# Layer 3: deeper buffer rings and per-slot semaphores for gathers, loads and scatters, with a later destination scatter

A Trainium2 kernel in raw Bass, reviewed for correctness before it was run.

## The reference

~~~python
import numpy as np
import jax
import jax.numpy as jnp
def _softmax(x, axis=-1):
    return jax.nn.softmax(x, axis=axis)
def _gelu(x):
    return jax.nn.gelu(x, approximate=True)
def _silu(x):
    return jax.nn.silu(x)
def _sigmoid(x):
    return jax.nn.sigmoid(x)
def _layernorm(x, axis=-1, eps=1e-05):
    m = jnp.mean(x, axis=axis, keepdims=True)
    v = jnp.var(x, axis=axis, keepdims=True)
    return (x - m) / jnp.sqrt(v + eps)
def _scatter_add(tgt, idx, src, axis=0):
    return tgt.at[idx].add(src)
def _segment_sum(src, seg, n):
    return jax.ops.segment_sum(src, seg, n)
kernel_name = 'mk_gnn_resnorm_d4_gnn_r64_86caaf'
def setup_inputs(seed: int=0):
    np.random.seed(seed)
    _w = jnp.asarray
    def _rec_inputs():
        import jax
        import jax.numpy as jnp
        _gk = jax.random.key(seed)
        x = -0.0003713 + 1 * jax.random.normal(jax.random.fold_in(_gk, 1), (100000, 128), jnp.float32)
        src = jax.random.randint(jax.random.fold_in(_gk, 2), (25000,), 0, 100000, jnp.int32)
        dst = jnp.minimum((100000 * jax.random.uniform(jax.random.fold_in(_gk, 3), (25000,)) ** 2.0).astype(jnp.int32), 99999)
        _o = jnp.argsort(dst, stable=True)
        src = src[_o]
        dst = dst[_o]
        edge_weight = jax.random.uniform(jax.random.fold_in(_gk, 13), (25000,), jnp.float32, 0.0, 1)
        return (x, src, dst, edge_weight)
    x, src, dst, edge_weight = _rec_inputs()
    def _L0_gnn_setup():
        import jax, jax.numpy as jnp
        import numpy as np
        N_NODES = 100000
        N_EDGES = 50000
        D_IN = 128
        D_OUT = 128
        key = jax.random.key(seed)
        k1, k2, k3, k4, k5, k6 = jax.random.split(key, 6)
        x = jax.random.normal(k1, (N_NODES, D_IN), dtype=jnp.float32)
        edge_row = jax.random.randint(k2, (N_EDGES,), 0, N_NODES)
        edge_col = jax.random.randint(k3, (N_EDGES,), 0, N_NODES)
        edge_vals = jax.random.uniform(k4, (N_EDGES,), dtype=jnp.float32)
        stdv = 1.0 / np.sqrt(D_OUT)
        weight = jax.random.uniform(k5, (D_IN, D_OUT), dtype=jnp.float32, minval=-stdv, maxval=stdv)
        bias_param = jax.random.uniform(k6, (D_OUT,), dtype=jnp.float32, minval=-stdv, maxval=stdv)
        return {'x': x, 'edge_row': edge_row, 'edge_col': edge_col, 'edge_vals': edge_vals, 'weight': weight, 'bias_param': bias_param}
    _L0_gnn_all = _L0_gnn_setup()
    _L0_gnn_in = {k: v for k, v in _L0_gnn_all.items() if k in ('weight', 'bias_param')}
    del _L0_gnn_all
    def _L1_gnn_setup():
        import jax, jax.numpy as jnp
        import numpy as np
        N = 100000
        E = 9375
        D_IN = 128
        D_OUT = 128
        K = 2
        ALPHA = 0.5
        key = jax.random.key(seed)
        k1, k2, k3, k4 = jax.random.split(key, 4)
        x = jax.random.normal(k1, (N, D_IN), dtype=jnp.float32)
        edge_index = jax.random.randint(k2, (2, E), 0, N, dtype=jnp.int64)
        W = jax.random.normal(k3, (D_OUT, D_IN), dtype=jnp.float32) * (1.0 / np.sqrt(D_IN))
        b = jax.random.normal(k4, (D_OUT,), dtype=jnp.float32) * 0.01
        return {'x': x, 'edge_index': edge_index, 'W': W, 'b': b}
    _L1_gnn_all = _L1_gnn_setup()
    _L1_gnn_in = {k: v for k, v in _L1_gnn_all.items() if k in ('W', 'b')}
    del _L1_gnn_all
    def _L2_gnn_setup():
        import jax, jax.numpy as jnp
        import numpy as np
        N, E, F = (50000, 12500, 128)
        DELTA = 1.0
        EPS = 1e-05
        def _pna_forward(x, edge_index, W_pre, b_pre, W_post, b_post, W_lin, b_lin):
            src, dst = (edge_index[0], edge_index[1])
            n = x.shape[0]
            h = jnp.concatenate([x[dst], x[src]], axis=-1)
            m = h @ W_pre.T + b_pre
            deg = jax.ops.segment_sum(jnp.ones((m.shape[0],), m.dtype), dst, num_segments=n)
            deg_c = jnp.maximum(deg, 1.0)[:, None]
            has_edge = (deg > 0)[:, None]
            mx = jax.ops.segment_max(m, dst, num_segments=n)
            mx = jnp.where(has_edge, mx, 0.0)
            mn = jax.ops.segment_min(m, dst, num_segments=n)
            mn = jnp.where(has_edge, mn, 0.0)
            s1 = jax.ops.segment_sum(m, dst, num_segments=n)
            s2 = jax.ops.segment_sum(m * m, dst, num_segments=n)
            mean = s1 / deg_c
            var = s2 / deg_c - mean * mean
            std = jnp.sqrt(jax.nn.relu(var) + EPS)
            agg = jnp.concatenate([mx, mn, mean, std], axis=-1)
            log_deg = jnp.log(deg_c + 1.0)
            amp = log_deg / DELTA
            att = DELTA / log_deg
            scaled = jnp.concatenate([agg, agg * amp, agg * att], axis=-1)
            out = jnp.concatenate([x, scaled], axis=-1) @ W_post.T + b_post
            return out @ W_lin.T + b_lin
        key = jax.random.key(seed)
        ks = jax.random.split(key, 6)
        x = jax.random.normal(ks[0], (N, F), dtype=jnp.float32)
        edge_index = jax.random.randint(ks[1], (2, E), 0, N, dtype=jnp.int32)
        W_pre = jax.random.normal(ks[2], (F, 2 * F), dtype=jnp.float32) * (2 * F) ** (-0.5)
        b_pre = jnp.zeros((F,), jnp.float32)
        W_post = jax.random.normal(ks[3], (F, 13 * F), dtype=jnp.float32) * (13 * F) ** (-0.5)
        b_post = jnp.zeros((F,), jnp.float32)
        W_lin = jax.random.normal(ks[4], (F, F), dtype=jnp.float32) * F ** (-0.5)
        b_lin = jnp.zeros((F,), jnp.float32)
        return {'x': x, 'edge_index': edge_index, 'W_pre': W_pre, 'b_pre': b_pre, 'W_post': W_post, 'b_post': b_post, 'W_lin': W_lin, 'b_lin': b_lin}
    _L2_gnn_all = _L2_gnn_setup()
    _L2_gnn_in = {k: v for k, v in _L2_gnn_all.items() if k in ('W_pre', 'b_pre', 'W_post', 'b_post', 'W_lin', 'b_lin')}
    del _L2_gnn_all
    def _L3_gnn_setup():
        import jax, jax.numpy as jnp
        import numpy as np
        N_NODES = 100000
        N_EDGES = 25000
        D_IN = 128
        D_OUT = 128
        key = jax.random.key(seed)
        k1, k2, k3, k4 = jax.random.split(key, 4)
        x = jax.random.normal(k1, (N_NODES, D_IN), dtype=jnp.float32)
        edge_index = jax.random.randint(k2, (2, N_EDGES), 0, N_NODES, dtype=jnp.int64)
        scale = 1.0 / np.sqrt(D_IN)
        W_l = jax.random.normal(k3, (D_OUT, D_IN), dtype=jnp.float32) * scale
        W_r = jax.random.normal(k4, (D_OUT, D_IN), dtype=jnp.float32) * scale
        b = jnp.zeros((D_OUT,), dtype=jnp.float32)
        return {'x': x, 'edge_index': edge_index, 'W_l': W_l, 'W_r': W_r, 'b': b}
    _L3_gnn_all = _L3_gnn_setup()
    _L3_gnn_in = {k: v for k, v in _L3_gnn_all.items() if k in ('W_l', 'W_r', 'b')}
    del _L3_gnn_all
    return {'x': x, 'src': src, 'dst': dst, 'edge_weight': edge_weight, 'L0_gnn_weight': _L0_gnn_in['weight'], 'L0_gnn_bias_param': _L0_gnn_in['bias_param'], 'L1_gnn_W': _L1_gnn_in['W'], 'L1_gnn_b': _L1_gnn_in['b'], 'L2_gnn_W_pre': _L2_gnn_in['W_pre'], 'L2_gnn_b_pre': _L2_gnn_in['b_pre'], 'L2_gnn_W_post': _L2_gnn_in['W_post'], 'L2_gnn_b_post': _L2_gnn_in['b_post'], 'L2_gnn_W_lin': _L2_gnn_in['W_lin'], 'L2_gnn_b_lin': _L2_gnn_in['b_lin'], 'L3_gnn_W_l': _L3_gnn_in['W_l'], 'L3_gnn_W_r': _L3_gnn_in['W_r'], 'L3_gnn_b': _L3_gnn_in['b']}
def reference(x, src, dst, edge_weight, L0_gnn_weight, L0_gnn_bias_param, L1_gnn_W, L1_gnn_b, L2_gnn_W_pre, L2_gnn_b_pre, L2_gnn_W_post, L2_gnn_b_post, L2_gnn_W_lin, L2_gnn_b_lin, L3_gnn_W_l, L3_gnn_W_r, L3_gnn_b):
    import jax
    import jax.numpy as jnp
    def _L0_gnn_ref(x, edge_row, edge_col, edge_vals, weight, bias_param):
        import jax, jax.numpy as jnp
        import numpy as np
        N_NODES = 100000
        N_EDGES = 50000
        D_IN = 128
        D_OUT = 128
        support = x @ weight
        messages = edge_vals[:, None] * support[edge_col]
        output = jax.ops.segment_sum(messages, edge_row, num_segments=N_NODES)
        return output + bias_param
    def _L1_gnn_ref(x, edge_index, W, b):
        import jax, jax.numpy as jnp
        import numpy as np
        N = 100000
        E = 9375
        D_IN = 128
        D_OUT = 128
        K = 2
        ALPHA = 0.5
        n = x.shape[0]
        loops = jnp.tile(jnp.arange(n, dtype=edge_index.dtype)[None, :], (2, 1))
        ei = jnp.concatenate([edge_index, loops], axis=1)
        row, col = (ei[0], ei[1])
        deg = jnp.zeros((n,), dtype=x.dtype).at[col].add(1.0)
        deg_inv_left = jnp.where(deg > 0, deg ** (-ALPHA), 0.0)
        deg_inv_right = jnp.where(deg > 0, deg ** (ALPHA - 1.0), 0.0)
        edge_weight = (deg_inv_left[row] * deg_inv_right[col])[:, None]
        for _ in range(K):
            x = jnp.zeros_like(x).at[row].add(edge_weight * x[col])
        return x @ W.T + b
    def _L2_gnn_ref(x, edge_index, W_pre, b_pre, W_post, b_post, W_lin, b_lin):
        import jax, jax.numpy as jnp
        import numpy as np
        N, E, F = (50000, 12500, 128)
        DELTA = 1.0
        EPS = 1e-05
        def _pna_forward(x, edge_index, W_pre, b_pre, W_post, b_post, W_lin, b_lin):
            src, dst = (edge_index[0], edge_index[1])
            n = x.shape[0]
            h = jnp.concatenate([x[dst], x[src]], axis=-1)
            m = h @ W_pre.T + b_pre
            deg = jax.ops.segment_sum(jnp.ones((m.shape[0],), m.dtype), dst, num_segments=n)
            deg_c = jnp.maximum(deg, 1.0)[:, None]
            has_edge = (deg > 0)[:, None]
            mx = jax.ops.segment_max(m, dst, num_segments=n)
            mx = jnp.where(has_edge, mx, 0.0)
            mn = jax.ops.segment_min(m, dst, num_segments=n)
            mn = jnp.where(has_edge, mn, 0.0)
            s1 = jax.ops.segment_sum(m, dst, num_segments=n)
            s2 = jax.ops.segment_sum(m * m, dst, num_segments=n)
            mean = s1 / deg_c
            var = s2 / deg_c - mean * mean
            std = jnp.sqrt(jax.nn.relu(var) + EPS)
            agg = jnp.concatenate([mx, mn, mean, std], axis=-1)
            log_deg = jnp.log(deg_c + 1.0)
            amp = log_deg / DELTA
            att = DELTA / log_deg
            scaled = jnp.concatenate([agg, agg * amp, agg * att], axis=-1)
            out = jnp.concatenate([x, scaled], axis=-1) @ W_post.T + b_post
            return out @ W_lin.T + b_lin
        return _pna_forward(x, edge_index, W_pre, b_pre, W_post, b_post, W_lin, b_lin)
    def _L3_gnn_ref(x, edge_index, W_l, W_r, b):
        import jax, jax.numpy as jnp
        import numpy as np
        N_NODES = 100000
        N_EDGES = 25000
        D_IN = 128
        D_OUT = 128
        src = edge_index[0]
        dst = edge_index[1]
        n = x.shape[0]
        agg = jax.ops.segment_sum(x[src], dst, num_segments=n)
        cnt = jax.ops.segment_sum(jnp.ones_like(src, dtype=x.dtype), dst, num_segments=n)
        mean = agg / jnp.maximum(cnt, 1.0)[:, None]
        out = jnp.einsum('nd,od->no', mean, W_l) + b + jnp.einsum('nd,od->no', x, W_r)
        return jax.nn.relu(out)
    edge_index = jnp.stack([src, dst])
    x = _layernorm(x + _L0_gnn_ref(x, src, dst, edge_weight, L0_gnn_weight, L0_gnn_bias_param), axis=-1)
    x = _layernorm(x + _L1_gnn_ref(x, edge_index, L1_gnn_W, L1_gnn_b), axis=-1)
    x = _layernorm(x + _L2_gnn_ref(x, edge_index, L2_gnn_W_pre, L2_gnn_b_pre, L2_gnn_W_post, L2_gnn_b_post, L2_gnn_W_lin, L2_gnn_b_lin), axis=-1)
    x = _layernorm(x + _L3_gnn_ref(x, edge_index, L3_gnn_W_l, L3_gnn_W_r, L3_gnn_b), axis=-1)
    return x
_drawn_inputs = setup_inputs
def setup_inputs(seed=0):
    import zlib
    import numpy as np
    out = dict(_drawn_inputs(seed))
    spreads = {'L2_gnn_b_pre': (0.0, 0.305),
     'L2_gnn_b_post': (0.0, 0.1),
     'L2_gnn_b_lin': (0.0, 0.1),
     'L3_gnn_b': (0.0, 0.1)}
    factors = {'L1_gnn_b': 6.589}
    for name, (base, spread) in spreads.items():
        noise = np.random.default_rng([zlib.crc32(name.encode()), seed]).standard_normal(out[name].shape)
        drawn = base * np.exp(spread * noise) if base else spread * noise
        out[name] = jnp.asarray(drawn.astype(out[name].dtype))
    for name, factor in factors.items():
        out[name] = (out[name] * factor).astype(out[name].dtype)
    return out
~~~

## The kernel before

This version passed the check below.

Parts that the change does not touch are left out, as marked.

~~~python
from contextlib import ExitStack
from functools import partial
import concourse.bass as bass
from concourse import mybir
ALU = mybir.AluOpType
ACT = mybir.ActivationFunctionType
F32 = mybir.dt.float32
F16 = mybir.dt.float16
BF16 = mybir.dt.bfloat16
I32 = mybir.dt.int32
P = 128
D = 128
EPS = 1e-5
LN2 = 0.6931471805599453
BIG = 3.0e38
N = 100000
E = 25000
T = 4
STEP = T * P
NSTEP = -(-E // STEP)
SLOTS = NSTEP * STEP
TILES = SLOTS // P
FAR = 1 << 20
LO_BITS = 8
LO = 1 << LO_BITS
HI_PARTS = 4
HI_ROWS = -(-(N + 1) // (LO * HI_PARTS))
HI = HI_PARTS * HI_ROWS
ROWS = HI * LO
WIDE = D + 4
DINV, COUNT, SRC_END, DST_END = 0, 1, 2, 3
COLS = 256
LISTED = P * COLS
ID_BITS = 15
HALFWAY = 50000.5
FLOOR = 8192
SWEEP = -(-N // STEP)
B_0, B_LOC, B_ALONE, B_2, B_3, B_ONE, BIASES = 0, D, 3 * D, 5 * D, 6 * D, 7 * D, 8 * D
def wait(eng, sem, count):
    if count > 0:
        eng.wait_ge(sem, count)
def stepped(steps, stages):
    for place in range(steps + max(lag for lag, _ in stages)):
        for lag, body in stages:
# ... lines 45 to 57 left out
SORT_OPS, TO_LB, TO_LA = counts_of_sort()
def gnn_kernel(nc, x_t, x_wide, keys, edges, w0, b0, w1, b1, w_pre, b_pre, w_post, b_post,
               w_lin, b_lin, w_l, w_r, b3, out):
    with ExitStack() as ctx:
        def sb(name, shape, dt=F32):
            return ctx.enter_context(nc.sbuf_tensor(name, shape, dt))
        def dram(name, shape, dt=F32):
            return nc.dram_tensor(name, shape, dt, kind="Internal").ap()
# ... lines 66 to 79 left out
        bank = [ctx.enter_context(nc.psum_tensor(f"bank{i}", [P, 512], F32)) for i in range(4)]
        double = [ctx.enter_context(nc.psum_tensor(f"double{i}", [P, 1024], F32)) for i in range(2)]
# ... lines 82 to 125 left out
        def over_tiles(a):
            return a.rearrange("p (t d) -> p t d", t=1).broadcast_to([a.shape[0], T, a.shape[1]])
        def by_slot(table, j, half=0):
            return table[half * SLOTS + j * STEP:half * SLOTS + (j + 1) * STEP, :]\
                .rearrange("(t p) d -> p t d", p=P)
        def to_all(line, j):
            return line[j * STEP:(j + 1) * STEP].rearrange("(a s) -> a s", a=1).broadcast_to([P, STEP])
        def of_step(listed, j):
            return listed[:, T * j:T * (j + 1)]
        def gather(pool, to, table, idx, done, bound):
            return pool.indirect_dma_start(
                out=to, out_offset=None, in_=table, in_offset=bass.IndirectOffsetOnAxis(ap=idx, axis=0),
                bounds_check=bound, oob_is_err=False).then_inc(done, 16)
        def scatter(pool, table, idx, rows, done, bound):
            return pool.indirect_dma_start(
                out=table, out_offset=bass.IndirectOffsetOnAxis(ap=idx, axis=0), in_=rows, in_offset=None,
                bounds_check=bound, oob_is_err=False).then_inc(done, 16)
        def phase(build, *args):
            sems, memory = [], ExitStack()
            def sem(name):
                sems.append(nc.alloc_semaphore(f"{name}_{len(sems)}_{nc.next_id()}"))
                return sems[-1]
            def room(name, shape, dt=F32):
                return memory.enter_context(nc.sbuf_tensor(f"{name}_{nc.next_id()}", shape, dt))
# ... lines 150 to 160 left out
        def prepare(block, sem, room):
# ... lines 162 to 265 left out
            FIELDS = ((0, 0), (0, LO_BITS), (1, 0), (1, LO_BITS))
            WIDTHS = (LO, HI, LO, HI)
            AT = (0, LO, LO + HI, 2 * LO + HI)
# ... lines 269 to 306 left out
            def _(pool):
# ... lines 308 to 325 left out
                pool.wait_ge(constants, 2)
                pool.tensor_tensor(center[:], ident[:], mean_of[:], ALU.subtract).then_inc(constants2, 1)
                pool.wait_ge(bias_made, 1)
                pool.wait_ge(cols_in, 16 * 8)
# ... lines 330 to 343 left out
            def _(act):
                act.wait_ge(turned, 1)
                act.copy(turned_w[:, 0:4], four(bank[0][:]))
                act.copy(turned_w[:, 4:8], four(bank[1][:])).then_inc(turned_out, 1)
# ... lines 348 to 386 left out
            def _(pe):
# ... lines 388 to 394 left out
                pe.matmul(bank[1][:, 2 * D:3 * D], ident[:], center[:], start=False, stop=True)
                pe.matmul(bank[1][:, 3 * D:4 * D], w1_raw[:], center[:], start=True, stop=True).then_inc(turned, 1)
                pe.wait_ge(turned_out, 1)
                pe.wait_ge(cols_in, 16 * 8)
# ... lines 399 to 852 left out
        def norm_shift(dve, ln, j):
            norm_rstd(dve, ln, j)
            wait(dve, ln.rstd, j + 1)
            dve.scalar_tensor_tensor(out=ln.shift_sb[:, j % 2], in0=ln.moments_sb[:, j % 2, :, 0], scalar=-1.0,
                                     in1=ln.rstd_sb[:, j % 2], op0=ALU.mult, op1=ALU.mult).then_inc(ln.shift, 1)
        def norm_rows(act, ln, j, rows, to):
            wait(act, ln.shift, j + 1)
            for t in range(T):
                last = act.activation(to[:, t], rows[:, t], ACT.Identity, scale=ln.rstd_sb[:, j % 2, t:t + 1],
                                      bias=ln.shift_sb[:, j % 2, t:t + 1])
            return last
        def steps_of(side):
            return (NSTEP - side + 3) // 4
        def layer_0(block, sem, room):
# ... lines 867 to 940 left out
            def _(sp):
# ... lines 942 to 945 left out
                def store(j):
                    par = j % 2
                    wait(sp, uv_made, j + 1)
                    sp.dma_start(by_slot(u_all, j), u_out[:, par]).then_inc(stored_u[par], 16)
                    sp.dma_start(by_slot(u_all, j, 1), loc_u_out[:, par]).then_inc(stored_u[par], 16)
                    sp.dma_start(by_slot(v_all, j, 1), loc_v_out[:, par]).then_inc(stored_u[par], 16)
                    wait(sp, base_made, j + 1)
                    sp.dma_start(by_slot(base_slots, j), base_out[:, par]).then_inc(stored_base[par], 16)
                def store_y1(j):
                    par = j % 2
                    wait(sp, y1_made, j + 1)
                    sp.dma_start(by_slot(y1_all, j, 1), loc_y1_out[:, par]).then_inc(stored_y1[par], 16)
                stepped(NSTEP, [(0, load), (0, partial(dn.load, sp)), (3, store), (4, store_y1),
                                (3, partial(dn.store, sp))])
# ... lines 960 to 966 left out
            def _(pe):
                def turn(j):
                    wait(pe, gathered[j % 4], 128 * (j // 4 + 1))
                    wait(pe, copied, j)
                    for t in range(T):
                        mm = pe.transpose(turn_bank[:, t * P:(t + 1) * P], xd[:, j % 4, t, 0:D], ident[:])
                    mm.then_inc(turned, 1)
                def locate(j):
                    wait(pe, copied, j + 1)
# ... lines 976 to 996 left out
            def _(act):
                def copy(j):
                    wait(act, turned, j + 1)
                    wait(act, located, j - 1)
                    wait(act, weighted, j - 1)
# ... lines 1002 to 1124 left out
        def hop_1(block, sem, room):
# ... lines 1126 to 1157 left out
            def _(pool):
# ... lines 1159 to 1162 left out
                def gather_u(j):
                    wait(pool, turned, j - 3)
                    for t in range(T):
                        tile = T * j + t
# ... lines 1167 to 1176 left out
            def _(sp):
                def load(j):
                    wait(sp, turned, j - 3)
                    sp.dma_start(own_u[:, j % 4], by_slot(u_all, j)).then_inc(own_in[j % 4], 16)
                    wait(sp, scanned, j - 1)
                    sp.dma_start(keep_row[:, j % 2], to_all(keep_line[0], j)).then_inc(keep_in[j % 2], 16)
                def store(j):
                    wait(sp, v_made, j + 1)
                    sp.dma_start(by_slot(v_all, j), v_out[:, j % 4]).then_inc(stored[j % 4], 16)
                sp.wait_ge(lists_made, 1)
                sp.dma_start(second_recs.rearrange("(t p) c -> p t c", p=P), made_recs[:]).then_inc(recs_out, 16)
# ... lines 1188 to 1190 left out
                for n in range(4):
                    sp.wait_ge(stored[n], 16 * steps_of(n))
            @block.tensor
            def _(pe):
                def turn(j):
                    wait(pe, gathered[j % 4], 64 * (j // 4 + 1))
                    wait(pe, own_in[j % 4], 16 * (j // 4 + 1))
                    wait(pe, scanned, j)
                    for t in range(T):
                        to = bank[0][:, t * P:(t + 1) * P]
                        pe.matmul(to, ud[:, j % 4, t], ident[:], start=True, stop=False)
                        mm = pe.matmul(to, own_u[:, j % 4, t], ident[:], start=False, stop=True)
                    mm.then_inc(turned, 1)
                def turn_back(j):
                    wait(pe, scanned, j + 1)
# ... lines 1206 to 1228 left out
            def _(dve):
# ... lines 1230 to 1255 left out
                dve.wait_ge(halves, 2)
                dve.tensor_tensor(src_rows_id[:], hidden[:], first_recs[:, :, 0], ALU.add).then_inc(lists_made, 1)
                dve.wait_ge(zeroed, 1)
                def scan(j):
                    par = j % 2
                    wait(dve, turned, j + 1)
                    wait(dve, keep_in[par], 16 * (j // 2 + 1))
                    wait(dve, returned, j - 1)
# ... lines 1264 to 1272 left out
        def hop_2(block, sem, room):
# ... lines 1274 to 1319 left out
            def _(pool):
                bound = pool.to_reg(2 * SLOTS - 1)
                for j in range(NSTEP):
                    wait(pool, turned, j - 3)
                    for t in range(T):
                        tile = T * j + t
                        gather(pool, vd[:, j % 4, t], v_all, hop_id[:, tile:tile + 1], gathered[j % 4], bound)
            @block.sync
            def _(sp):
                def load(j):
                    wait(sp, turned, j - 3)
                    sp.dma_start(own_v[:, j % 4], by_slot(v_all, j)).then_inc(own_in[j % 4], 16)
                    wait(sp, summed, j - 3)
                    sp.dma_start(base[:, j % 4], by_slot(base_slots, j)).then_inc(base_in[j % 4], 16)
                    wait(sp, scanned, j - 1)
                    sp.dma_start(keep_row[:, j % 2], to_all(keep_line[0], j)).then_inc(keep_in[j % 2], 16)
                def store(j):
                    wait(sp, y1_made, j + 1)
                    sp.dma_start(by_slot(y1_all, j), y1_out[:, j % 4]).then_inc(stored_y1[j % 4], 16)
                def store_after(j):
                    wait(sp, z_made, j + 1)
                    sp.dma_start(by_slot(z_slots, j), z_out[:, j % 2]).then_inc(stored_z[j % 2], 16)
                    wait(sp, y2_made, j + 1)
                    sp.dma_start(by_slot(y2_all, j), y2_out[:, j % 4]).then_inc(stored_y2[j % 4], 16)
                def store_y3(j):
                    wait(sp, y3_made, j + 1)
                    sp.dma_start(by_slot(y3_slots, j), y3_out[:, j % 2]).then_inc(stored_y3[j % 2], 16)
                sp.wait_ge(lists_made, 1)
                sp.dma_start(inv_n_line.rearrange("(t p a) -> p t a", p=P, a=1),
# ... lines 1349 to 1354 left out
                for n in range(4):
                    sp.wait_ge(stored_y1[n], 16 * steps_of(n))
                    sp.wait_ge(stored_y2[n], 16 * steps_of(n))
                for n in range(2):
                    times = (NSTEP - n + 1) // 2
# ... lines 1360 to 1362 left out
            def _(pe):
                def turn(j):
                    wait(pe, gathered[j % 4], 64 * (j // 4 + 1))
                    wait(pe, own_in[j % 4], 16 * (j // 4 + 1))
                    wait(pe, scanned, j)
                    wait(pe, z_made, j)
                    for t in range(T):
                        to = bank[0][:, t * P:(t + 1) * P]
                        pe.matmul(to, vd[:, j % 4, t], ident[:], start=True, stop=False)
                        mm = pe.matmul(to, own_v[:, j % 4, t], ident[:], start=False, stop=True)
                    mm.then_inc(turned, 1)
                def project(j):
                    wait(pe, scanned, j + 1)
                    wait(pe, summed, j)
                    wait(pe, y1_copied, j)
                    for t in range(T):
# ... lines 1379 to 1408 left out
            def _(act):
# ... lines 1410 to 1415 left out
                def make_y1(j):
                    wait(act, stored_y1[j % 4], 16 * (j // 4))
                    norm_rows(act, ln1, j, pre[:, j % 2], y1_out[:, j % 4]).then_inc(y1_made, 1)
                def take_z(j):
                    wait(act, three_made, j + 1)
                    wait(act, stored_z[j % 2], 16 * (j // 2))
                    act.copy(z_out[:, j % 2], four(bank[0][:])).then_inc(z_made, 1)
                def make_y2(j):
                    wait(act, stored_y2[j % 4], 16 * (j // 4))
                    wait(act, summed3, j - 3)
                    norm_rows(act, ln2, j, four(bank[2][:]), y2_out[:, j % 4]).then_inc(y2_made, 1)
                def make_y3(j):
                    wait(act, stored_y3[j % 2], 16 * (j // 2))
                    norm_rows(act, ln3, j, sum3[:, j % 2], y3_out[:, j % 2]).then_inc(y3_made, 1)
                stepped(NSTEP, [
                    (2, partial(dn.act_out, act)), (1, partial(dn.act_sq2, act)), (3, make_y3), (2, make_y2),
# ... lines 1432 to 1437 left out
            def _(dve):
# ... lines 1439 to 1441 left out
                dve.tensor_copy(z_id[:], taken_recs[:, :, 2])
                dve.tensor_copy(y2_id[:], taken_recs[:, :, 3])
                dve.tensor_scalar(hidden[:], ends[1][:], -1.0, -float(FAR), ALU.add, ALU.mult).then_inc(inverse, 1)
                dve.wait_ge(inverse, 2)
                dve.tensor_tensor(dst_rows_id[:], hidden[:], taken_recs[:, :, 0], ALU.add).then_inc(lists_made, 1)
                dve.wait_ge(logged, 1)
                dve.tensor_copy(amplify[:], logs[:])
                dve.reciprocal(attenuate[:], logs[:]).then_inc(lists_made, 1)
                dve.wait_ge(zeroed, 1)
                def scan(j):
                    par = j % 2
                    wait(dve, turned, j + 1)
                    wait(dve, keep_in[par], 16 * (j // 2 + 1))
                    wait(dve, projected, j - 1)
# ... lines 1456 to 1458 left out
                def add_base(j):
# ... lines 1460 to 1462 left out
                    for t in range(T):
                        last = dve.scalar_tensor_tensor(out=pre[:, j % 2, t], in0=bank[1][:, t * D:(t + 1) * D],
                                                        scalar=of_src[:, T * j + t, DINV:DINV + 1],
                                                        in1=base[:, j % 4, t], op0=ALU.mult, op1=ALU.add)
                    last.then_inc(summed, 1)
                def stats_1(j):
                    wait(dve, summed, j + 1)
                    norm_stats(dve, ln1, j, [pre[:, j % 2, t] for t in range(T)])
                def stats_2(j):
                    wait(dve, three_made, j + 1)
# ... lines 1473 to 1481 left out
                def sum_3(j):
                    wait(dve, base3_made, j + 1)
                    wait(dve, y2_made, j + 1)
                    wait(dve, y3_made, j - 1)
                    dve.scalar_tensor_tensor(out=sum3[:, j % 2], in0=base3[:], scalar=0.0, in1=y2_out[:, j % 4],
                                             op0=ALU.max, op1=ALU.add).then_inc(summed3, 1)
                def stats_3(j):
                    wait(dve, summed3, j + 1)
                    norm_stats(dve, ln3, j, [sum3[:, j % 2, t] for t in range(T)])
                stepped(NSTEP, [
                    (2, stats_3), (1, partial(dn.dve_stats, dve)), (0, partial(dn.dve_first, dve)),
                    (1, partial(dn.dve_var, dve)), (1, stats_2), (1, partial(dn.dve_shift, dve)),
# ... lines 1494 to 1498 left out
        def layer_2(block, sem, room):
# ... lines 1500 to 1513 left out
            plain = room("plain", [P, 2, D])
            pre = room("pre", [P, 2, T, D])
            y2_out = room("y2_out", [P, 4, T, D])
            gathered = [sem(f"gathered{n}") for n in range(4)]
            rows_in = [sem(f"rows_in{n}") for n in range(2)]
            stored = [sem(f"stored{n}") for n in range(4)]
            zeroed = sem("zeroed")
            turned = sem("turned")
            copied = sem("copied")
            message = sem("message")
# ... lines 1524 to 1536 left out
            amplified = sem("amplified")
            summed = sem("summed")
            y2_made = sem("y2_made")
            ln = Norm(sem, room, "y2")
            dn = dense(sem, room, 3 * NSTEP, NSTEP)
            KEEP, LOW, HIGH, INV = range(4)
            @block.gpsimd
            def _(pool):
                bound = pool.to_reg(2 * SLOTS - 1)
                bound_z = pool.to_reg(SLOTS - 1)
                for j in range(NSTEP):
                    wait(pool, message, j - 3)
                    for t in range(T):
                        tile = T * j + t
                        gather(pool, y1d[:, j % 4, t], y1_all, own_id[:, tile:tile + 1], gathered[j % 4], bound)
                        gather(pool, zs[:, j % 4, t], z_slots, z_id[:, tile:tile + 1], gathered[j % 4], bound_z)
            @block.sync
            def _(sp):
# ... lines 1555 to 1559 left out
                def store(j):
                    wait(sp, y2_made, j + 1)
                    sp.dma_start(by_slot(y2_all, j, 1), y2_out[:, j % 4]).then_inc(stored[j % 4], 16)
                stepped(NSTEP, [(0, load), (0, partial(dn.load, sp)), (3, partial(dn.store, sp)), (4, store)])
                dn.all_stored(sp)
                for n in range(4):
                    sp.wait_ge(stored[n], 16 * steps_of(n))
            @block.tensor
            def _(pe):
                def turn(j):
                    wait(pe, gathered[j % 4], 128 * (j // 4 + 1))
                    wait(pe, copied, j)
                    for t in range(T):
                        mm = pe.transpose(bank[1][:, t * P:(t + 1) * P], y1d[:, j % 4, t], ident[:])
                    mm.then_inc(turned, 1)
                def messages(j):
                    wait(pe, copied, j + 1)
                    wait(pe, messages_out, 2 * j)
                    pe.matmul(bank[0][:], w_dst_t, own_turned[:, j % 2], start=True, stop=True)
                    for t in range(T):
                        mm = pe.matmul(bank[0][:, t * P:(t + 1) * P], zs[:, j % 4, t], ident[:], start=False, stop=True,
                                       skip_group_check=True)
                    mm.then_inc(message, 1)
                def project(ts, j):
# ... lines 1584 to 1586 left out
                    for t in ts:
                        tile = T * j + t
                        to = bank[2 + t % 2]
                        some = slice(t * P, (t + 1) * P)
                        wait(pe, summed, tile - 1)
                        pe.matmul(to[:, 0:3 * D], agg_max[:, par, some], w_agg[:, 0, :], start=True, stop=False)
                        pe.matmul(to[:, 0:D], own_turned[:, par, some], w_own, start=False, stop=False,
# ... lines 1594 to 1597 left out
                        mm.then_inc(projected, 1)
                stepped(NSTEP, [
                    (2, partial(dn.pe_rows, pe)), (0, turn), (1, partial(dn.pe_first, pe)),
                    (2, partial(project, (0, 1))), (1, partial(dn.pe_var0, pe)), (2, partial(project, (2, 3))),
                    (1, partial(dn.pe_second, pe)), (0, messages)])
            @block.scalar
            def _(act):
                def copy(j):
                    wait(act, turned, j + 1)
                    wait(act, projected, T * (j - 1))
                    act.copy(own_turned[:, j % 2], bank[1][:]).then_inc(copied, 1)
# ... lines 1609 to 1623 left out
                def take_plain(ts, j):
                    for t in ts:
                        tile = T * j + t
                        wait(act, projected, tile + 1)
                        wait(act, amplified, tile - 1)
                        act.copy(plain[:, t % 2], bank[2 + t % 2][:, 0:D]).then_inc(plain_out, 1)
                def make_y2(j):
                    wait(act, stored[j % 4], 16 * (j // 4))
                    norm_rows(act, ln, j, pre[:, j % 2], y2_out[:, j % 4]).then_inc(y2_made, 1)
                stepped(NSTEP, [
                    (2, partial(take_plain, (2, 3))), (0, copy), (1, partial(dn.act_root1, act)),
                    (2, partial(dn.act_root3, act)), (1, square_mean), (1, partial(dn.act_sq2, act)),
# ... lines 1636 to 1640 left out
            def _(dve):
# ... lines 1642 to 1664 left out
                    wait(dve, dev_made, j)
                    dve.tensor_tensor(var[:], agg_sq[:, par], rows[:, par, INV], ALU.mult).then_inc(sq_scaled, 1)
                def variance(j):
                    wait(dve, sq_scaled, j + 1)
                    wait(dve, mean_squared, j + 1)
                    dve.tensor_tensor(var[:], var[:], mean_sq[:], ALU.subtract).then_inc(var_made, 1)
                    wait(dve, var_made, j + 1)
                    dve.tensor_scalar(var[:], var[:], 0.0, None, ALU.max).then_inc(var_cut, 1)
                def extremes(j):
                    par = j % 2
                    wait(dve, messages_out, 2 * j + 1)
                    wait(dve, rows_in[par], 64 * (j // 2 + 1))
                    wait(dve, found_max, j)
                    wait(dve, projected, T * (j - 1))
                    dve.tensor_tensor_scan(agg_max[:, par], rows[:, par, LOW], msg[:], agg_max[:, 1 - par, last_of],
                                           ALU.add, ALU.max).then_inc(found_max, 1)
                    wait(dve, found_min, j)
                    dve.tensor_tensor_scan(agg_min[:, par], rows[:, par, HIGH], msg[:], agg_min[:, 1 - par, last_of],
                                           ALU.add, ALU.min).then_inc(found_min, 1)
                def add_scaled(ts, j):
                    par = j % 2
                    for t in ts:
                        tile = T * j + t
                        psum = bank[2 + t % 2]
                        wait(dve, plain_out, tile + 1)
                        wait(dve, y2_made, j - 1)
                        dve.scalar_tensor_tensor(out=pre[:, par, t], in0=psum[:, D:2 * D],
                                                 scalar=amplify[:, tile:tile + 1],
                                                 in1=plain[:, t % 2], op0=ALU.mult, op1=ALU.add).then_inc(amplified, 1)
                        wait(dve, amplified, tile + 1)
                        dve.scalar_tensor_tensor(out=pre[:, par, t], in0=psum[:, 2 * D:3 * D],
                                                 scalar=attenuate[:, tile:tile + 1], in1=pre[:, par, t],
                                                 op0=ALU.mult, op1=ALU.add).then_inc(summed, 1)
                def stats(j):
                    wait(dve, summed, T * (j + 1))
                    norm_stats(dve, ln, j, [pre[:, j % 2, t] for t in range(T)])
                stepped(NSTEP, [
                    (2, partial(norm_shift, dve, ln)), (2, partial(dn.dve_shift, dve)),
                    (0, partial(dn.dve_first, dve)), (1, partial(dn.dve_var, dve)), (0, sum_messages),
                    (1, partial(add_scaled, (2, 3))), (0, partial(dn.dve_second, dve)), (0, sum_squares),
                    (0, variance), (0, partial(dn.dve_q2, dve)), (0, extremes), (1, stats),
                    (0, partial(dn.dve_third, dve)), (0, partial(add_scaled, (0, 1))),
                    (0, partial(dn.dve_stats, dve))])
        phase(layer_2)
        def layer_3(block, sem, room):
            y2s = room("y2s", [P, 4, T, D])
            own = room("own", [P, 4, T, D])
            src_rows = room("src_rows", [P, 4, T, D])
            keep_row = room("keep_row", [P, 2, STEP])
            agg = room("agg", [P, 2, STEP])
            own_turned = room("own_turned", [P, 2, STEP])
            own_part = room("own_part", [P, 2, T, D])
            joined_rows = room("joined_rows", [P, T, D])
            pre = room("pre", [P, 2, T, D])
            y3_out = room("y3_out", [P, 4, T, D])
            gathered = [sem(f"gathered{n}") for n in range(4)]
            own_in = [sem(f"own_in{n}") for n in range(4)]
            src_rows_in = [sem(f"src_rows_in{n}") for n in range(4)]
            keep_in = [sem(f"keep_in{n}") for n in range(2)]
            src_scattered = [sem(f"src_scattered{n}") for n in range(4)]
            scattered = [sem(f"scattered{n}") for n in range(4)]
            zeroed = sem("zeroed")
            turned = sem("turned")
            scanned = sem("scanned")
            own_in_cols = sem("own_in_cols")
            own_copied = sem("own_copied")
            own_projected = sem("own_projected")
            own_out = sem("own_out")
            projected = sem("projected")
            joined = sem("joined")
            summed = sem("summed")
            y3_made = sem("y3_made")
            ln = Norm(sem, room, "y3")
            @block.gpsimd
            def _(pool):
                bound = pool.to_reg(2 * SLOTS - 1)
                bound_out = pool.to_reg(N - 1)
                def gather_y2(j):
                    wait(pool, turned, j - 3)
                    for t in range(T):
                        tile = T * j + t
                        gather(pool, y2s[:, j % 4, t], y2_all, y2_id[:, tile:tile + 1], gathered[j % 4], bound)
                def scatter_src(j):
                    wait(pool, src_rows_in[j % 4], 16 * (j // 4 + 1))
                    for t in range(T):
                        tile = T * j + t
                        scatter(pool, out, src_rows_id[:, tile:tile + 1], src_rows[:, j % 4, t], src_scattered[j % 4],
                                bound_out)
                def scatter_dst(j):
                    wait(pool, y3_made, j + 1)
                    for t in range(T):
                        tile = T * j + t
                        scatter(pool, out, dst_rows_id[:, tile:tile + 1], y3_out[:, j % 4, t], scattered[j % 4], bound_out)
                stepped(NSTEP, [(0, gather_y2), (1, scatter_src), (3, scatter_dst)])
                for n in range(4):
                    pool.wait_ge(src_scattered[n], 64 * steps_of(n))
                    pool.wait_ge(scattered[n], 64 * steps_of(n))
            @block.sync
            def _(sp):
                def load(j):
                    wait(sp, own_in_cols, j - 3)
                    wait(sp, summed, j - 3)
                    sp.dma_start(own[:, j % 4], by_slot(y2_all, j, 1)).then_inc(own_in[j % 4], 16)
                    wait(sp, scanned, j - 1)
                    sp.dma_start(keep_row[:, j % 2], to_all(keep_line[1], j)).then_inc(keep_in[j % 2], 16)
                    wait(sp, src_scattered[j % 4], 64 * (j // 4))
                    sp.dma_start(src_rows[:, j % 4], by_slot(y3_slots, j)).then_inc(src_rows_in[j % 4], 16)
                stepped(NSTEP, [(0, load)])
            @block.tensor
            def _(pe):
                def turn(j):
                    wait(pe, gathered[j % 4], 64 * (j // 4 + 1))
                    wait(pe, scanned, j)
                    for t in range(T):
                        mm = pe.transpose(bank[0][:, t * P:(t + 1) * P], y2s[:, j % 4, t], ident[:])
                    mm.then_inc(turned, 1)
                def turn_own(j):
                    wait(pe, own_in[j % 4], 16 * (j // 4 + 1))
                    wait(pe, own_copied, j)
                    for t in range(T):
                        mm = pe.transpose(bank[1][:, t * P:(t + 1) * P], own[:, j % 4, t], ident[:])
                    mm.then_inc(own_in_cols, 1)
                def project_own(j):
                    wait(pe, own_copied, j + 1)
                    wait(pe, own_out, j)
                    pe.matmul(four(bank[2][:]), ones3[:, 0:P], over_tiles(bias3[:, B_3:B_3 + D]), start=True, stop=True)
                    for t in range(T):
                        mm = pe.matmul(bank[2][:, t * D:(t + 1) * D], own_turned[:, j % 2, t * P:(t + 1) * P], w_r_t,
                                       start=False, stop=True, skip_group_check=True)
                    mm.then_inc(own_projected, 1)
                def project(j):
                    wait(pe, scanned, j + 1)
                    wait(pe, joined, j)
                    for t in range(T):
                        mm = pe.matmul(bank[3][:, t * D:(t + 1) * D], agg[:, j % 2, t * P:(t + 1) * P], w_l_t,
                                       start=True, stop=True)
                    mm.then_inc(projected, 1)
                stepped(NSTEP, [(0, turn_own), (0, turn), (0, project_own), (0, project)])
            @block.scalar
            def _(act):
                def copy_own(j):
                    wait(act, own_in_cols, j + 1)
                    wait(act, own_projected, j - 1)
                    act.copy(own_turned[:, j % 2], bank[1][:]).then_inc(own_copied, 1)
                def take_own(j):
                    wait(act, own_projected, j + 1)
                    wait(act, joined, j - 1)
                    act.copy(own_part[:, j % 2], four(bank[2][:])).then_inc(own_out, 1)
                def make_y3(j):
                    wait(act, scattered[j % 4], 64 * (j // 4))
                    norm_rows(act, ln, j, pre[:, j % 2], y3_out[:, j % 4]).then_inc(y3_made, 1)
                stepped(NSTEP, [(0, copy_own), (1, partial(norm_std, act, ln)), (0, take_own), (1, make_y3)])
            @block.vector
            def _(dve):
                dve.memset(agg[:], 0.0).then_inc(zeroed, 1)
                dve.wait_ge(zeroed, 1)
                def scan(j):
                    par = j % 2
                    wait(dve, turned, j + 1)
                    wait(dve, keep_in[par], 16 * (j // 2 + 1))
                    wait(dve, projected, j - 1)
                    wait(dve, scanned, j)
                    dve.tensor_tensor_scan(agg[:, par], keep_row[:, par], bank[0][:], agg[:, 1 - par, STEP - 1:STEP],
                                           ALU.mult, ALU.add).then_inc(scanned, 1)
                def join(j):
                    wait(dve, projected, j + 1)
                    wait(dve, own_out, j + 1)
                    wait(dve, summed, j)
                    for t in range(T):
                        last = dve.scalar_tensor_tensor(out=joined_rows[:, t], in0=bank[3][:, t * D:(t + 1) * D],
                                                        scalar=inv_n[:, T * j + t:T * j + t + 1],
                                                        in1=own_part[:, j % 2, t], op0=ALU.mult, op1=ALU.add)
                    last.then_inc(joined, 1)
                    wait(dve, joined, j + 1)
                    wait(dve, y3_made, j - 1)
                    dve.scalar_tensor_tensor(out=pre[:, j % 2], in0=joined_rows[:], scalar=0.0, in1=own[:, j % 4],
                                             op0=ALU.max, op1=ALU.add).then_inc(summed, 1)
                def stats(j):
                    wait(dve, summed, j + 1)
                    norm_stats(dve, ln, j, [pre[:, j % 2, t] for t in range(T)])
                stepped(NSTEP, [(0, scan), (1, join), (1, stats), (1, partial(norm_shift, dve, ln))])
        phase(layer_3)
_WEIGHTS = ["L0_gnn_weight", "L0_gnn_bias_param", "L1_gnn_W", "L1_gnn_b",
            "L2_gnn_W_pre", "L2_gnn_b_pre", "L2_gnn_W_post", "L2_gnn_b_post", "L2_gnn_W_lin", "L2_gnn_b_lin",
            "L3_gnn_W_l", "L3_gnn_W_r", "L3_gnn_b"]
def kernel(**inputs):
    import numpy as _np
    import concourse.bacc as _bacc
    from concourse.bass_utils import run_bass_kernel_spmd as _run
    x, src, dst, weight = (_np.asarray(inputs[name]) for name in ("x", "src", "dst", "edge_weight"))
    wide = _np.zeros((ROWS, WIDE), _np.float32)
    wide[:N, :D] = x
    keys = _np.full((LISTED,), N, _np.int32)
    keys[:E] = src
    edges = _np.zeros((SLOTS, 4), _np.int32)
    edges[:, 0:2] = N
    edges[:E, 0] = src
    edges[:E, 1] = dst
    edges[:E, 2] = _np.ascontiguousarray(weight, _np.float32).view(_np.int32)
    laid_out = {"x_turned": _np.ascontiguousarray(x.T), "x_wide": wide, "keys": keys.reshape(P, COLS), "edges": edges}
    nc = _bacc.Bacc("TRN2", target_bir_lowering=False, num_devices=1)
    arrays, args = {}, []
    for name in list(laid_out) + _WEIGHTS:
        a = laid_out[name] if name in laid_out else _np.ascontiguousarray(inputs[name])
        arrays[f"in_{name}_dram"] = a
        args.append(nc.dram_tensor(f"in_{name}_dram", a.shape, mybir.dt.from_np(a.dtype), kind="ExternalInput").ap())
    args.append(nc.dram_tensor("out_0_dram", (N, D), F32, kind="ExternalOutput").ap())
    gnn_kernel(nc, *args)
    r = _run(nc, [arrays], core_ids=[0])
    return r.results[0]["out_0_dram"]
~~~

## The change

The last layer streams its 49 steps through four-slot rings for the gathered rows, the nodes' own rows, the source rows and the finished rows. The change makes each ring eight slots, with one DMA semaphore per slot, so that the Pool queue's indirect DMAs and the sync queue's loads have more room before a slot is used again. The destination scatter moves one place later in the Pool order, so that Pool waits less for the normalisation before it issues the next gathers.

~~~diff
--- before.py
+++ after.py
@@ -1706,24 +1706,24 @@
                     (0, partial(dn.dve_third, dve)), (0, partial(add_scaled, (0, 1))),
                     (0, partial(dn.dve_stats, dve))])
         phase(layer_2)
         def layer_3(block, sem, room):
-            y2s = room("y2s", [P, 4, T, D])
-            own = room("own", [P, 4, T, D])
-            src_rows = room("src_rows", [P, 4, T, D])
+            y2s = room("y2s", [P, 8, T, D])
+            own = room("own", [P, 8, T, D])
+            src_rows = room("src_rows", [P, 8, T, D])
             keep_row = room("keep_row", [P, 2, STEP])
             agg = room("agg", [P, 2, STEP])
             own_turned = room("own_turned", [P, 2, STEP])
             own_part = room("own_part", [P, 2, T, D])
             joined_rows = room("joined_rows", [P, T, D])
             pre = room("pre", [P, 2, T, D])
-            y3_out = room("y3_out", [P, 4, T, D])
-            gathered = [sem(f"gathered{n}") for n in range(4)]
-            own_in = [sem(f"own_in{n}") for n in range(4)]
-            src_rows_in = [sem(f"src_rows_in{n}") for n in range(4)]
+            y3_out = room("y3_out", [P, 8, T, D])
+            gathered = [sem(f"gathered{n}") for n in range(8)]
+            own_in = [sem(f"own_in{n}") for n in range(8)]
+            src_rows_in = [sem(f"src_rows_in{n}") for n in range(8)]
             keep_in = [sem(f"keep_in{n}") for n in range(2)]
-            src_scattered = [sem(f"src_scattered{n}") for n in range(4)]
-            scattered = [sem(f"scattered{n}") for n in range(4)]
+            src_scattered = [sem(f"src_scattered{n}") for n in range(8)]
+            scattered = [sem(f"scattered{n}") for n in range(8)]
             zeroed = sem("zeroed")
             turned = sem("turned")
             scanned = sem("scanned")
             own_in_cols = sem("own_in_cols")
@@ -1739,51 +1739,51 @@
             def _(pool):
                 bound = pool.to_reg(2 * SLOTS - 1)
                 bound_out = pool.to_reg(N - 1)
                 def gather_y2(j):
-                    wait(pool, turned, j - 3)
+                    wait(pool, turned, j - 7)
                     for t in range(T):
                         tile = T * j + t
-                        gather(pool, y2s[:, j % 4, t], y2_all, y2_id[:, tile:tile + 1], gathered[j % 4], bound)
+                        gather(pool, y2s[:, j % 8, t], y2_all, y2_id[:, tile:tile + 1], gathered[j % 8], bound)
                 def scatter_src(j):
-                    wait(pool, src_rows_in[j % 4], 16 * (j // 4 + 1))
+                    wait(pool, src_rows_in[j % 8], 16 * (j // 8 + 1))
                     for t in range(T):
                         tile = T * j + t
-                        scatter(pool, out, src_rows_id[:, tile:tile + 1], src_rows[:, j % 4, t], src_scattered[j % 4],
+                        scatter(pool, out, src_rows_id[:, tile:tile + 1], src_rows[:, j % 8, t], src_scattered[j % 8],
                                 bound_out)
                 def scatter_dst(j):
                     wait(pool, y3_made, j + 1)
                     for t in range(T):
                         tile = T * j + t
-                        scatter(pool, out, dst_rows_id[:, tile:tile + 1], y3_out[:, j % 4, t], scattered[j % 4], bound_out)
-                stepped(NSTEP, [(0, gather_y2), (1, scatter_src), (3, scatter_dst)])
-                for n in range(4):
-                    pool.wait_ge(src_scattered[n], 64 * steps_of(n))
-                    pool.wait_ge(scattered[n], 64 * steps_of(n))
+                        scatter(pool, out, dst_rows_id[:, tile:tile + 1], y3_out[:, j % 8, t], scattered[j % 8], bound_out)
+                stepped(NSTEP, [(0, gather_y2), (1, scatter_src), (4, scatter_dst)])
+                for n in range(8):
+                    pool.wait_ge(src_scattered[n], 64 * ((NSTEP - n + 7) // 8))
+                    pool.wait_ge(scattered[n], 64 * ((NSTEP - n + 7) // 8))
             @block.sync
             def _(sp):
                 def load(j):
-                    wait(sp, own_in_cols, j - 3)
-                    wait(sp, summed, j - 3)
-                    sp.dma_start(own[:, j % 4], by_slot(y2_all, j, 1)).then_inc(own_in[j % 4], 16)
+                    wait(sp, own_in_cols, j - 7)
+                    wait(sp, summed, j - 7)
+                    sp.dma_start(own[:, j % 8], by_slot(y2_all, j, 1)).then_inc(own_in[j % 8], 16)
                     wait(sp, scanned, j - 1)
                     sp.dma_start(keep_row[:, j % 2], to_all(keep_line[1], j)).then_inc(keep_in[j % 2], 16)
-                    wait(sp, src_scattered[j % 4], 64 * (j // 4))
-                    sp.dma_start(src_rows[:, j % 4], by_slot(y3_slots, j)).then_inc(src_rows_in[j % 4], 16)
+                    wait(sp, src_scattered[j % 8], 64 * (j // 8))
+                    sp.dma_start(src_rows[:, j % 8], by_slot(y3_slots, j)).then_inc(src_rows_in[j % 8], 16)
                 stepped(NSTEP, [(0, load)])
             @block.tensor
             def _(pe):
                 def turn(j):
-                    wait(pe, gathered[j % 4], 64 * (j // 4 + 1))
+                    wait(pe, gathered[j % 8], 64 * (j // 8 + 1))
                     wait(pe, scanned, j)
                     for t in range(T):
-                        mm = pe.transpose(bank[0][:, t * P:(t + 1) * P], y2s[:, j % 4, t], ident[:])
+                        mm = pe.transpose(bank[0][:, t * P:(t + 1) * P], y2s[:, j % 8, t], ident[:])
                     mm.then_inc(turned, 1)
                 def turn_own(j):
-                    wait(pe, own_in[j % 4], 16 * (j // 4 + 1))
+                    wait(pe, own_in[j % 8], 16 * (j // 8 + 1))
                     wait(pe, own_copied, j)
                     for t in range(T):
-                        mm = pe.transpose(bank[1][:, t * P:(t + 1) * P], own[:, j % 4, t], ident[:])
+                        mm = pe.transpose(bank[1][:, t * P:(t + 1) * P], own[:, j % 8, t], ident[:])
                     mm.then_inc(own_in_cols, 1)
                 def project_own(j):
                     wait(pe, own_copied, j + 1)
                     wait(pe, own_out, j)
@@ -1810,10 +1810,10 @@
                     wait(act, own_projected, j + 1)
                     wait(act, joined, j - 1)
                     act.copy(own_part[:, j % 2], four(bank[2][:])).then_inc(own_out, 1)
                 def make_y3(j):
-                    wait(act, scattered[j % 4], 64 * (j // 4))
-                    norm_rows(act, ln, j, pre[:, j % 2], y3_out[:, j % 4]).then_inc(y3_made, 1)
+                    wait(act, scattered[j % 8], 64 * (j // 8))
+                    norm_rows(act, ln, j, pre[:, j % 2], y3_out[:, j % 8]).then_inc(y3_made, 1)
                 stepped(NSTEP, [(0, copy_own), (1, partial(norm_std, act, ln)), (0, take_own), (1, make_y3)])
             @block.vector
             def _(dve):
                 dve.memset(agg[:], 0.0).then_inc(zeroed, 1)
@@ -1836,9 +1836,9 @@
                                                         in1=own_part[:, j % 2, t], op0=ALU.mult, op1=ALU.add)
                     last.then_inc(joined, 1)
                     wait(dve, joined, j + 1)
                     wait(dve, y3_made, j - 1)
-                    dve.scalar_tensor_tensor(out=pre[:, j % 2], in0=joined_rows[:], scalar=0.0, in1=own[:, j % 4],
+                    dve.scalar_tensor_tensor(out=pre[:, j % 2], in0=joined_rows[:], scalar=0.0, in1=own[:, j % 8],
                                              op0=ALU.max, op1=ALU.add).then_inc(summed, 1)
                 def stats(j):
                     wait(dve, summed, j + 1)
                     norm_stats(dve, ln, j, [pre[:, j % 2, t] for t in range(T)])
~~~

## The check

The check is the build for the chip, then a run in the instruction-level simulator with its race detector on. The run must end, and the outputs must be finite and agree with the reference within bounds. The ways it can end:

A. it passes
B. a data race: two accesses to the same memory (SBUF, PSUM or DRAM) that nothing orders, a PSUM bank conflict among them
C. a semaphore race: a wait that different increments can meet, or an increment or clear that is not ordered with a wait and can change what the wait sees
D. deadlock or hang: instructions wait on each other for ever, whether the build finds the cycle, the simulator stops, or the run times out
E. NaN or inf turns up in an output or on the way
F. wrong values: finite, but they differ from the reference by more than the check allows
G. a read of memory that was never written or still holds another tile's data, or an access out of bounds
H. the build refuses the kernel: no space, an operand or instruction that the hardware rules do not allow, or a check of the builder such as low-precision accumulation
I. the chip stops the program with an error

## The review, before the run

NSTEP is 49 and T is 4. Each step adds 64 to a gather or scatter semaphore and 16 to a load semaphore.

**Slot reuse**
- `y2s`: `wait(pool, turned, j - 7)` means that turns 0..j-8 are done. The last reader of slot j % 8 is turn j-8. Safe.
- `own`: it has two readers, `turn_own` and the DVE `join`. `load` waits for both `own_in_cols` and `summed` at j-7, which covers step j-8. `join` reads `own[:, j % 8]`, the same slot. Its arrival is ordered through `own_out`, `own_projected`, `own_copied` and `own_in_cols`.
- `src_rows`: `wait(sp, src_scattered[j % 8], 64 * (j // 8))` needs all four scatters of step j-8. For j=8 that is 64, the whole of step 0.
- `y3_out`: `make_y3` waits for `scattered[j % 8]` at `64 * (j // 8)`, and the scatter waits for `y3_made` at j+1. Safe.
- `keep_row`, `agg`, `pre`, `own_part`, `own_turned` and `joined_rows` keep their depth and waits. None of them relied on the four-slot rings. For example, `pre` is guarded by `y3_made` at j-1.
- No `j % 4` is left in this layer.

**Semaphore counts**
- Waits of the form `64 * (j // 8 + 1)` and `16 * (j // 8 + 1)` match one fill per eight steps.
- A slot's next fill is issued only after its former count was waited for, so two fills never share an open count. On `gathered`, for instance, gather j follows turn j-8, which waited for the preceding total.
- Final drain, `(NSTEP - n + 7) // 8`: n=0 gives 7 (0, 8, …, 48), n=1 gives 6 (1, …, 41) and n=7 gives 6 (7, …, 47). The sum is 7 + 7·6 = 49. The old `steps_of`, which counts by four, is no longer used here.

**Deadlock**
At place p Pool runs gather p, source scatter p-1 and destination scatter p-4.
- Source scatter p-1 needs load p-1, hence `scanned` at p-2, that is scan p-3. Its gather is already issued. The chain back through project, join and `make_y3` reaches only destination scatters about fifteen steps old.
- Load p-1 needs source scatter p-9, issued at place p-8.
- Destination scatter p-4 needs `make_y3(p-4)`, which ACT runs at its place p-3 after `take_own(p-3)`. PE must therefore pass turn p-3, whose gather was issued three places earlier.
- No wait points forward to Pool work that comes later in its order.

**DRAM `out`**
More scatters may be in flight. Source and destination scatters were already unordered for nearby steps, so their valid rows had to be disjoint before. Delaying the destination scatter adds no new requirement. Hidden rows carry `FAR` and padding carries N, and both lie above `bound_out`.

**Uninitialised data**
Steps 4 to 7 now land in slots not yet filled in this layer instead of reused slots, so a gather index out of bounds there would leave whatever those bytes held before. `y2_id` has to point into the two halves of `y2_all`, bounded by `2 * SLOTS - 1`, for every real edge. Steps 0 to 3 already met such slots without trouble. Padding exists only in step 48, which reuses slot 0. `src_rows` is filled by a plain full load.

**Space**
Four rings grow from 8 KiB to 16 KiB per partition, adding 32 KiB. The layer's visible rooms come to 64 + 22 = 86 KiB plus the small norm tiles. The Trainium skill's SBUF page gives about 208 KiB usable. Rooms belong to a phase, and this one has no `dense` pass, so hop_2 and layer_2 are plausibly as large. Semaphores grow by 20, to around 60 in this phase. The per-phase `sems` list suggests that they are released, though that code is not shown.

**Numerics**
Unchanged; the same operations run in the same order on each row.

The least trusted place is the allocation, because the persistent tiles and the release of semaphores are hidden. The first fills of slots 4 to 7 come next.

A 0.92, B 0.02, C 0.01, D 0.01, E 0.005, F 0.01, G 0.01, H 0.01, I 0.005

Forecast: A

## The result

The version passed the check. It also gave the right result on a Trainium2 chip.

## Which parts matter

Each of these was run through the same check:

- the change without its part at lines 1719 to 1725 (from `y3_out = room("y3_out", [P, 4, T, D])`) of the kernel before: was refused by the build ("IndexError: list index out of range /   line 1738, in layer_3: @block.gpsimd /   line 1758, in _: stepped(NSTEP, [(0, gather_y2), (1, scatter_src), (4, scatter_dst)])")
- the change without its part at lines 1743 to 1761 (from `wait(pool, turned, j - 3)`) of the kernel before: deadlocked ("DeadlockException: Deadlock detected! / simulate(): machine quiescent with 6 timeline(s) still parked — deadlock: /   core 0 I-48055: parked on SemWait { wait: SyncWait { sync_type: semaphore, id: 116, ant_name: Some("src_rows_in0_16_47945"), wait_mode: sem_ge_imm, wait_value: Some(32), wait_reg: None }, receive_overhead_ns: 8 }")
- the change without its part at lines 1765 to 1771 (from `wait(sp, own_in_cols, j - 3)`) of the kernel before: deadlocked ("DeadlockException: Deadlock detected! / simulate(): machine quiescent with 5 timeline(s) still parked — deadlock: /   core 0 I-48048: parked on SemWait { wait: SyncWait { sync_type: semaphore, id: 120, ant_name: Some("src_rows_in4_20_47949"), wait_mode: sem_ge_imm, wait_value: Some(16), wait_reg: None }, receive_overhead_ns: 8 }")

## Why

The change holds because the modulus 8 appears on both sides of every ring, and each reuse wait still names the step that last used the slot.

**Slot reuse.**
- Gather j writes `y2s[:, j % 8, t]` after `wait(pool, turned, j - 7)`. That count means turns 0 to j-8 are done, and turn j-8 was the slot's last reader. Writing j - 8 there would have left turn j-8 outside what that wait covers (not run).
- `own` has two readers, the PE's `turn_own` and the DVE's `join`. `load` keeps both waits, on `own_in_cols` and on `summed`, at j - 7.
- If `join` had kept `own[:, j % 4]`, step 4 would have read slot 0 in place of slot 4. That is the wrong step's rows, and nothing would order the read against load 8, whose wait on `summed` covers join 0 alone: wrong values or a data race (not run).
- `src_rows` and `y3_out` are refilled after `64 * (j // 8)` on their own scatter semaphore, so all four scatters of step j-8 have landed.

**Semaphore index and count.** NSTEP is 49. The runs with a part left out show what happened when the lists or one queue kept the old depth.
- With the old semaphore lists, the build stops with the index error. If `stepped` runs its stages in list order, as its visible head suggests, the first use past the end is `gathered[4]` in gather 4.
- With the old Pool block, the printed waiter is `src_rows_in0`, value 32. That is Pool's source scatter of step 4, at its place 5. The first 16 came from load 0, and the second could come only from load 8. In SP's order load 8 follows load 6, which waits for `scanned` at 5. Scan 4 needs turn 4, which waits for `gathered[4]`. Pool had already issued gather 4, but on `gathered[0]`, and the old block never posts to index 4.
- With the old `load`, the printed waiter is `src_rows_in4`, value 16, again the source scatter of step 4. SP had posted that load to index 0 and never posts to index 4, so no increment exists. `turn_own` of step 4 lacks `own_in[4]` in the same way.

**One semaphore per slot in flight.** Load j follows the source scatters of step j-8, which had waited for the former total of `src_rows_in`. Gathers, own rows and both scatters have the same chain, so an early count from a later fill cannot satisfy an earlier wait.

**Final drain.** `(NSTEP - n + 7) // 8` gives 7 for n = 0 and 6 for n = 1 to 7, which sums to 49. The old `steps_of(0)` gives 13, so slot 0 would have been asked for 832 where only 448 ever arrives: a hang at the end (not run).

**Order of the destination scatter.** With lag 4, place p waits for `make_y3(p-4)`. On ACT this follows `take_own(p-3)`, and so needs PE to pass turn p-3. Pool issued that gather three places earlier, so the wait points backwards. Lag 3 needs no gather later than p-2, also issued earlier, so the new lag was not what kept the order safe. It was not run apart from the rest of the Pool part.

**Space.** The four rings add 32 KiB per partition and the lists add 20 semaphores. The build accepted both.

The evidence does not settle whether the deeper rings are faster. The edits to `turn`, `turn_own`, `make_y3` and `join`, and the tile depths alone, were not run separately.

## On a chip

The version also gave the right result on a Trainium2 chip. A right result does not prove an order that depends on timing: the Trainium skill's "DMA: Bandwidth & Descriptors" says DMAs are not ordered by sharing a queue, so the extra scatters that may now be in flight into `out` rely on their valid rows being disjoint, and not all of the code that makes those row lists is printed. No timing is shown.

## The review in hindsight

The forecast was right. Three steps decided it. The first was the match of `64 * (j // 8 + 1)` and `16 * (j // 8 + 1)` with one fill per eight steps. The second was the drain counted out as 7 + 7·6 = 49. The third was the walk through Pool's place p, which ended with "No wait points forward to Pool work that comes later in its order".

"No `j % 4` is left in this layer" turned out to be the most telling check: the two deadlocks came from restoring four-slot indices on one queue only, and the build refusal from restoring four-entry lists.

The review named allocation as the least trusted place, because persistent tiles and semaphore release are left out above. The build settled that. No real flaw shows.

## What to carry to other kernels

When a ring's depth changes, follow the slot index through every queue that fills, reads, signals or drains it. Pool alone, or the sync queue's load alone, left on the old modulus deadlocked here at step 4, the first step whose index differs. Where the last reader raises a semaphore once per step, recompute the reuse wait as step minus depth plus one; check every reader of the slot, and recount the fills per slot in the final drain with the real trip count. Keep one DMA semaphore per slot in flight, and check that a slot's next fill is issued after its former total was waited for, so that a later transfer does not fill an earlier count.
